# A change to a kernel

A Trainium2 kernel in Tile for eight cores. Each change is traced through the code before it is run; then its result is given, and at the end why.

## The reference

~~~python
import numpy as np
import jax
import jax.numpy as jnp
def _softmax(x, axis=-1):
    return jax.nn.softmax(x, axis=axis)
def _gelu(x):
    return jax.nn.gelu(x, approximate=True)
def _silu(x):
    return jax.nn.silu(x)
def _sigmoid(x):
    return jax.nn.sigmoid(x)
def _layernorm(x, axis=-1, eps=1e-05):
    m = jnp.mean(x, axis=axis, keepdims=True)
    v = jnp.var(x, axis=axis, keepdims=True)
    return (x - m) / jnp.sqrt(v + eps)
def _scatter_add(tgt, idx, src, axis=0):
    return tgt.at[idx].add(src)
def _segment_sum(src, seg, n):
    return jax.ops.segment_sum(src, seg, n)
kernel_name = 'mk_rec_standalone_d1_rec_r8_39ea29'
def setup_float32(seed: int=0):
    np.random.seed(seed)
    _w = jnp.asarray
    def _rec_inputs():
        import jax
        import jax.numpy as jnp
        _rk = jax.random.key(0)
        r_features = jax.random.uniform(jax.random.fold_in(_rk, 1), (512, 2, 5128), jnp.float32, 0.0, 1)
        r_stm = 0.00782532 + 1.00527 * jax.random.normal(jax.random.fold_in(_rk, 2), (512, 2, 1), jnp.float32)
        return (r_features, r_stm)
    r_features, r_stm = _rec_inputs()
    def _L0_rec_setup():
        import jax, jax.numpy as jnp
        import numpy as np
        B, P, NUM_FEATURES, M = (512, 2, 5128, 512)
        key = jax.random.key(0)
        ks = jax.random.split(key, 8)
        return {'features': jax.random.uniform(ks[0], (B, P, NUM_FEATURES), dtype=jnp.float32), 'stm': jax.random.normal(ks[1], (B, P, 1), dtype=jnp.float32), 'W_ft': jax.random.normal(ks[2], (M, NUM_FEATURES), dtype=jnp.float32) * 0.01, 'b_ft': jax.random.normal(ks[3], (M,), dtype=jnp.float32) * 0.01, 'W1': jax.random.normal(ks[4], (32, 2 * M), dtype=jnp.float32) * 0.05, 'b1': jax.random.normal(ks[5], (32,), dtype=jnp.float32) * 0.05, 'W2': jax.random.normal(ks[6], (1, 32), dtype=jnp.float32) * 0.1, 'b2': jax.random.normal(ks[7], (1,), dtype=jnp.float32) * 0.1}
    _L0_rec_all = _L0_rec_setup()
    _L0_rec_in = {k: v for k, v in _L0_rec_all.items() if k in ('W_ft', 'b_ft', 'W1', 'b1', 'W2', 'b2')}
    del _L0_rec_all
    return {'r_features': r_features, 'r_stm': r_stm, 'L0_rec_W_ft': _L0_rec_in['W_ft'], 'L0_rec_b_ft': _L0_rec_in['b_ft'], 'L0_rec_W1': _L0_rec_in['W1'], 'L0_rec_b1': _L0_rec_in['b1'], 'L0_rec_W2': _L0_rec_in['W2'], 'L0_rec_b2': _L0_rec_in['b2']}
def reference_float32(r_features, r_stm, L0_rec_W_ft, L0_rec_b_ft, L0_rec_W1, L0_rec_b1, L0_rec_W2, L0_rec_b2):
    import jax
    import jax.numpy as jnp
    def _L0_rec_ref(features, stm, W_ft, b_ft, W1, b1, W2, b2):
        import jax, jax.numpy as jnp
        import numpy as np
        B, P, NUM_FEATURES, M = (512, 2, 5128, 512)
        w = jnp.einsum('bpf,mf->bpm', features, W_ft) + b_ft
        accumulator = stm * w
        l1_x = jnp.clip(accumulator, 0.0, 1.0).reshape(features.shape[0], -1)
        l2_x = jnp.clip(l1_x @ W1.T + b1, 0.0, 1.0)
        return l2_x @ W2.T + b2
    y = _L0_rec_ref(r_features, r_stm, L0_rec_W_ft, L0_rec_b_ft, L0_rec_W1, L0_rec_b1, L0_rec_W2, L0_rec_b2)
    return y
_drawn_inputs = setup_float32
def setup_float32(seed=0):
    import zlib
    import numpy as np
    out = dict(_drawn_inputs(seed))
    spreads = {}
    factors = {'L0_rec_b_ft': 2.8}
    for name, (base, spread) in spreads.items():
        noise = np.random.default_rng([zlib.crc32(name.encode()), seed]).standard_normal(out[name].shape)
        drawn = base * np.exp(spread * noise) if base else spread * noise
        out[name] = jnp.asarray(drawn.astype(out[name].dtype))
    for name, factor in factors.items():
        out[name] = (out[name] * factor).astype(out[name].dtype)
    return out
def setup_inputs():
    return {k: jnp.asarray(v).astype(jnp.bfloat16) for k, v in setup_float32(0).items()}
def reference(**inputs):
    out = reference_float32(**{k: v.astype(jnp.float32) for k, v in inputs.items()})
    return jax.tree.map(lambda v: v.astype(jnp.bfloat16), out)
~~~

## The kernel

This version passes the check below.

~~~python
from concourse import bass, mybir
from concourse.libnrt import (
    PhysicalAddress,
    get_dma_mask_from_physical,
    logical_to_physical_core_id,
)
from concourse.masks import make_identity
CHIP = 8
NODE = 128
AX = ("core_a", "core_b", "hbm")
KT = 5
FS = 641
PAIRS = [("A", 4), ("B", 6), ("C", 2)]
STEP = {2 * _j + _s: (_n, _q, _s) for _j, (_n, _q) in enumerate(PAIRS) for _s in range(2)}
STEP[6] = ("s", 1, 0)
def input_shard_spec():
    return {
        "L0_rec_W_ft": (None, AX),
        "r_stm": (AX, None, None),
    }
def _mask(src, dst, n):
    free = get_dma_mask_from_physical(src, dst)
    eng = [e for e in range(16) if free >> e & 1][:n]
    return sum(1 << e for e in eng), len(eng)
def kernel(tc, ins, outs):
    nc = tc.nc
    bf = mybir.dt.bfloat16
    f32 = mybir.dt.float32
    A = mybir.AluOpType
    ET = mybir.EngineType
    RELU = mybir.ActivationFunctionType.Relu
    COPY = mybir.ActivationFunctionType.Copy
    X, W = ins["r_features"], ins["L0_rec_W_ft"]
    Xr = X[:, :, :].rearrange("b p f -> (b p) f")
    out = outs[0]
    with (
        tc.sbuf_pool(name="s", bufs=1) as pool,
        tc.psum_pool(name="ring", bufs=4) as ring,
        tc.psum_pool(name="pone", bufs=1) as pone,
    ):
        wn = pool.tile([128, 4, FS], bf, name="wn")
        xn = [pool.tile([128, 640], bf, name=f"xn{s}") for s in range(2)]
        xp = {n: pool.tile([128, 8, 160], bf, name=f"xp{n}") for n in "BC"}
        xb = pool.tile([128, 4, 160], bf, name="xb")
        xo = pool.tile([128, 640], bf, name="xo")
        wt = pool.tile([128, KT, 512], bf, name="wt")
        xtc = pool.tile([128, KT, 256], bf, name="xtc")
        xt = {i: pool.tile([128, KT, 128], bf, name=f"xt{i}") for i in (0, 1, 2, 3, 6, 7)}
        xt |= {4 + s: xtc[:, :, 128 * s : 128 * s + 128] for s in range(2)}
        part = [pool.tile([128, 512], bf, name=f"part{s}") for s in range(6)]
        part += [pool.tile([128, 256], bf, name=f"part6{h}") for h in range(2)]
        recv = {f"{n}{j}": pool.tile([128, 512], bf, name=f"recv{n}{j}") for n, _ in PAIRS for j in range(2)}
        recv |= {f"s{h}": pool.tile([128, 256], bf, name=f"recvs{h}") for h in range(2)}
        slots = list(recv)
        sums = {n: pool.tile([128, 512], bf, name=f"sum{n}") for n in ("A", "B", "AB", "AC", "all")}
        ident = pool.tile([128, 128], bf, name="ident")
        diag = pool.tile([128, 128], bf, name="diag")
        junk = pool.tile([128, 512], bf, name="junk")
        xlt = pool.tile([9, 128], bf, name="xlt")
        stm_b = pool.tile([9, 128], bf, name="stm_b")
        xl9 = pool.tile([128, 128], bf, name="xl9")
        wl9 = pool.tile([128, 512], bf, name="wl9")
        wlr = pool.tile([1, 512], bf, name="wlr")
        stm_c = pool.tile([128, 1], bf, name="stm_c")
        stm_f = pool.tile([128, 1], f32, name="stm_f")
        w1n = pool.tile([128, 8, 32], bf, name="w1n")
        w1t = pool.tile([128, 8, 32], bf, name="w1t")
        b1r = pool.tile([1, 32], bf, name="b1r")
        b2r = pool.tile([1, 1], bf, name="b2r")
        w2c = pool.tile([32, 1], bf, name="w2c")
        ones = pool.tile([1, 64], bf, name="ones")
        warm = pool.tile([1, 64], bf, name="warm")
        l1 = [pool.tile([128, 128], bf, name=f"l1{h}") for h in range(4)]
        l2 = pool.tile([32, 64], bf, name="l2")
        res = pool.tile([1, 64], bf, name="res")
        clip = pool.tile([128, 128], f32, name="clip")
        one_c = pool.tile([128, 1], f32, name="one_c")
        gat = pool.tile([1, 8, 64], bf, name="gat")
        bank = [pone.tile([128, 512], f32, name=f"bank{h}") for h in range(4)]
        red = [t[:, 0:128] for t in bank]
        with (
            tc.manual_schedule(engines={ET.PE, ET.DVE, ET.Activation, ET.SP, ET.Pool}),
            tc.collective(
                replica_groups=[list(range(8))],
                shared_outs=[r[:] for r in recv.values()] + [gat[:], wl9[0:8, :]],
                sems=6,
            ) as cc,
        ):
            nc.vector.memset(xlt[:], 1.0)
            nc.vector.memset(junk[:], 0.0)
            make_identity(nc, ident[:])
            def xor(p, s):
                return (p | s) - (p & s)
            def load_w(mb, eng):
                eng.dma_start(out=wn[:, mb, :], in_=W[128 * mb : 128 * mb + 128, :])
            load_w(0, nc.scalar)
            load_w(1, nc.scalar)
            pid = nc.sync.partition_id()
            f0 = pid * FS
            pair = ((pid + 4) & 6) * 128
            def load_a(s):
                nc.sync.dma_start(out=xn[s][:], in_=Xr[bass.ds(pair + 128 * s, 128), bass.ds(f0, 640)])
            load_a(0)
            load_w(2, nc.sync)
            load_w(3, nc.sync)
            load_a(1)
            def quarters(dst, row, n):
                for i in range(4):
                    nc.sync.dma_start(
                        out=dst[32 * i : 32 * i + 32],
                        in_=Xr[bass.ds(row, n), bass.ds(f0 + 160 * i, 160)].rearrange("(j b) c -> b j c", b=32),
                    )
            for n, q in PAIRS[1:]:
                quarters(xp[n], xor(pid & 6, q) * 128, 256)
            quarters(xb, xor(pid, 1) * 128, 128)
            nc.sync.dma_start(out=xo[:], in_=Xr[bass.ds(pid * 128, 128), bass.ds(f0, 640)])
            stm = ins["r_stm"][:, :, :].rearrange("b p o -> (b p o)")
            nc.gpsimd.dma_start(out=wlr[:], in_=W[:, 640:641].rearrange("m o -> o m"))
            nc.sync.dma_start(out=stm_b[:], in_=stm.unsqueeze(0).to_broadcast([9, 128]))
            nc.sync.dma_start(
                out=xlt[0:8, :], in_=Xr[bass.ds(pid * 128, 128), 640 : 8 * FS : FS].rearrange("n r -> r n")
            )
            w1v = ins["L0_rec_W1"][:, :].rearrange("n (c i a) -> i n c a", i=4, a=32)
            for i in range(4):
                nc.sync.dma_start(out=w1n[32 * i : 32 * i + 32], in_=w1v[i])
            nc.sync.dma_start(out=wl9[9:32, :], in_=junk[9:32, :])
            nc.sync.dma_start(out=wl9[8:9, :], in_=ins["L0_rec_b_ft"][:].unsqueeze(0))
            nc.sync.dma_start(out=b1r[:], in_=ins["L0_rec_b1"][:].unsqueeze(0))
            nc.sync.dma_start(out=b2r[:], in_=ins["L0_rec_b2"][:].unsqueeze(0))
            nc.sync.dma_start(out=w2c[:], in_=ins["L0_rec_W2"][:, :].rearrange("o k -> k o"))
            nc.vector.memset(ones[:], 1.0)
            nc.vector.memset(one_c[:], 1.0)
            nc.vector.memset(gat[:], 0.0)
            nc.vector.memset(wl9[32:64, :], 0.0)
            nc.vector.memset(wl9[64:128, :], 0.0)
            nc.vector.memset(xl9[:], 0.0)
            nc.scalar.copy(warm[:], ones[:])
            idle = ring.tile([128, 512], f32, name="acc")
            for w in (512, 512, 512, 512, 256):
                nc.tensor.matmul(idle[:, 0:w], lhsT=junk[:, 0:128], rhs=junk[:, 0:w], start=True, stop=True)
            def transposes(src, dst, spec):
                v = src[:, 0:640].rearrange("p (c k) -> p k c", k=KT)
                for t, ks, copy in spec:
                    t = t[:].bitcast(bf)[:, 0 : 128 * len(ks)].rearrange("p (k c) -> p k c", c=128)
                    for k in ks:
                        nc.tensor.transpose(t[:, k - ks[0], :], v[:, k], ident[:])
                    copy(dst[:, ks[0] : ks[-1] + 1, :], t)
            def wcols(mb):
                return wt[:, :, 128 * mb : 128 * mb + 128]
            def dve_xpose(dst, src):
                v = src.rearrange("p j (a k) -> p k j a", k=KT)
                for k in range(KT):
                    nc.vector.transpose(dst[:, k, :], v[:, k])
            def acc():
                return ring.tile([128, 512], f32, name="acc")
            def mm(a, i, lo=0, hi=512):
                for k in range(KT):
                    nc.tensor.matmul(a, lhsT=xt[i][:, k, :], rhs=wt[:, k, lo:hi], start=k == 0, stop=k == KT - 1)
            def into_red(src, lo, dg, mb, last=False):
                nc.tensor.matmul(
                    red[mb], lhsT=src[:, lo : lo + 128], rhs=dg, start=False, stop=last, skip_group_check=True
                )
            sem = {n: cc.sems[{"A": 0, "B": 0, "C": 1 + (n == "C1")}.get(n[0], 3 + (n == "s1"))] for n in slots}
            cnt = {}
            def send(steps):
                for arm in tc.SwitchCoreId([ET.Pool], n=2 * NODE):
                    par = arm.node_id_4 & 1
                    rank = arm.logical % CHIP
                    base = arm.logical % NODE - rank
                    src = arm.pa.phys % NODE
                    for i in steps:
                        n, q, s = STEP[min(i, 6)]
                        if n == "s":
                            to, slot = rank ^ 1, f"s{i - 6}"
                        else:
                            to, slot = ((rank & 6) ^ q) + s, f"{n}{rank & 1}"
                        dst = logical_to_physical_core_id(base + to, par, trn_type="TRN2")
                        pa = PhysicalAddress.from_phys(dst)
                        mask, cnt[slot] = _mask(src, dst, 8 if q & 4 else 16)
                        cc.remote_dma(
                            recv[slot][:], part[i][:], remote_sem=sem[slot],
                            pid=pa.pnc, routing_id=pa.rid, dma_engine_mask=mask,
                        )
            def arrived(*names):
                cc.wait_inc(sem[names[0]], sum(cnt[n] for n in names), acquire=[recv[n][:] for n in names])
            def add(dst, x, y):
                nc.vector.tensor_tensor(dst[:], x[:], y[:], op=A.add)
            vcopy, scopy = nc.vector.tensor_copy, nc.scalar.copy
            lo, hi, full = range(0, 2), range(2, 5), range(0, 5)
            transposes(wn[:, 0, :], wcols(0), [(bank[0], full, vcopy)])
            transposes(wn[:, 1, :], wcols(1), [(bank[1], full, scopy)])
            transposes(xn[0], xt[0], [(bank[3], lo, scopy), (bank[2], hi, vcopy)])
            transposes(wn[:, 2, :], wcols(2), [(bank[0], full, vcopy)])
            transposes(wn[:, 3, :], wcols(3), [(bank[1], lo, scopy), (bank[3], hi, vcopy)])
            a = acc()
            mm(a[:, 0:256], 0, 0, 256)
            transposes(xn[1], xt[1], [(bank[2], lo, scopy), (bank[0], hi, vcopy)])
            mm(a[:, 256:512], 0, 256, 512)
            nc.scalar.copy(part[0][:], a[:])
            cc.remote_dma_broadcast_einops(
                wl9[0:8, :], wlr[:], remote_sem=cc.sems[0], repeat="R p f -> S (R p) f"
            )
            nc.gpsimd.dma_start(out=stm_c[:], in_=stm.unsqueeze(1))
            for i in (2, 3):
                dve_xpose(xt[i], xp["B"][:, 4 * i - 8 : 4 * i - 4, :])
            dve_xpose(xtc, xp["C"][:])
            for i in range(1, 4):
                a = acc()
                mm(a[:], i)
                nc.scalar.copy(part[i][:], a[:])
            dve_xpose(xt[6], xb[:])
            for i in range(4, 6):
                a = acc()
                mm(a[:], i)
                nc.scalar.copy(part[i][:], a[:])
                if i == 4:
                    nc.scalar.copy(stm_f[:], stm_c[:])
                    nc.scalar.activation(diag[:], ident[:], COPY, scale=stm_f[:, 0:1])
            v = xo[:].rearrange("p (c k) -> p k c", k=KT)
            for k in range(KT):
                t = bank[k // 4][:, 128 * (k % 4) : 128 * (k % 4) + 128]
                nc.tensor.matmul(t, lhsT=v[:, k], rhs=diag[:], start=True, stop=True)
            scopy(xt[7][:, 0:4, :], bank[0][:].rearrange("p (k c) -> p k c", c=128))
            scopy(xt[7][:, 4, :], bank[1][:, 0:128])
            for h in range(2):
                a = acc()
                mm(a[:, 0:256], 6, 256 * h, 256 * h + 256)
                nc.scalar.copy(part[6 + h][:], a[:, 0:256])
            send(range(8))
            first = ("A0", "A1", "B0", "B1")
            cc.wait_inc(
                sem["A0"], 16 + sum(cnt[n] for n in first), acquire=[recv[n][:] for n in first] + [wl9[0:8, :]]
            )
            for n in ("C0", "C1", "s0", "s1"):
                arrived(n)
            for t in part[4:]:
                nc.gpsimd.memset(t[0:1, 0:1], 0.0)
            add(sums["A"], recv["A0"], recv["A1"])
            add(sums["B"], recv["B0"], recv["B1"])
            add(sums["AB"], sums["A"], sums["B"])
            nc.vector.tensor_tensor(xl9[0:9, :], xlt[:], stm_b[:], op=A.mult)
            add(sums["AC"], sums["AB"], recv["C0"])
            for h in range(2):
                c = slice(256 * h, 256 * h + 256)
                nc.vector.tensor_tensor(sums["all"][:, c], sums["AC"][:, c], recv[f"s{h}"][:], op=A.add)
            nc.vector.transpose(w1t[:].rearrange("p c n -> p (c n)"), w1n[:].rearrange("p c n -> p (c n)"))
            ps2 = acc()[0:32, 0:64]
            ps3 = acc()[0:1, 0:64]
            def own(mb, ks):
                for k in ks:
                    nc.tensor.matmul(
                        red[mb], lhsT=wt[:, k, 128 * mb : 128 * mb + 128], rhs=xt[7][:, k, :],
                        start=k == 0, stop=False, skip_group_check=True,
                    )
            def received(mb):
                into_red(recv["C1"], 128 * mb, diag[:], mb)
                into_red(sums["all"], 128 * mb, diag[:], mb, True)
                if mb == 0:
                    nc.scalar.activation(clip[:], red[mb], RELU, bias=one_c[:], scale=-1.0)
                    nc.scalar.activation(l1[mb][:], clip[:], RELU, bias=one_c[:], scale=-1.0)
                else:
                    nc.vector.tensor_scalar(l1[mb][:], red[mb], 0.0, 1.0, op0=A.max, op1=A.min)
            def layer1(mb):
                for p in range(2):
                    nc.tensor.matmul(
                        ps2, lhsT=w1t[:, 4 * p + mb, :], rhs=l1[mb][:, p::2],
                        start=False, stop=(mb == 3 and p == 1),
                    )
            for mb in range(3):
                own(mb, full)
            for mb in range(3):
                into_red(wl9, 128 * mb, xl9[:], mb)
            own(3, range(0, 3))
            for mb in range(3):
                received(mb)
            own(3, range(3, 5))
            into_red(wl9, 384, xl9[:], 3)
            received(3)
            nc.tensor.matmul(ps2, lhsT=b1r[:], rhs=ones[:], start=True, stop=False)
            nc.tensor.matmul(ps3, lhsT=b2r[:], rhs=ones[:], start=True, stop=False)
            for mb in (1, 2, 0, 3):
                layer1(mb)
            nc.vector.tensor_scalar(l2[:], ps2, 0.0, 1.0, op0=A.max, op1=A.min)
            nc.tensor.matmul(ps3, lhsT=w2c[:], rhs=l2[:], start=False, stop=True)
            nc.vector.tensor_copy(res[:], ps3)
            for arm in tc.SwitchCoreId([ET.Pool], n=2 * NODE):
                par = arm.node_id_4 & 1
                rank = arm.logical % CHIP
                base = arm.logical % NODE - rank
                dst = logical_to_physical_core_id(base, par, trn_type="TRN2")
                pa = PhysicalAddress.from_phys(dst)
                mask, n = _mask(arm.pa.phys % NODE, dst, 16)
                mask &= -mask
                cc.remote_dma(
                    gat[:, rank, :], res[:], remote_sem=cc.sems[5],
                    pid=pa.pnc, routing_id=pa.rid, dma_engine_mask=mask,
                )
            for arm in tc.SwitchCoreId([ET.Pool], n=2 * NODE):
                if arm.logical % CHIP == 0:
                    cc.wait_inc(cc.sems[5], 8, acquire=[gat[:]])
        nc.sync.dma_start(out=out[:, :].rearrange("(x n) o -> x (n o)", x=1), in_=gat[:].rearrange("p r n -> p (r n)"))
~~~

## The check

Each version is built for the chip and then run in the instruction-level simulator with its race detector on. The run must end, and the outputs must be finite and agree with the reference within bounds. A version can fail by a data race, a semaphore race, a deadlock, NaN or inf, wrong values, a read of memory that it has not written, or a refusal by the build. The simulator fills memory that was never written with NaN and refuses most reads of bytes that still belong to an earlier tile. Tile gives a tile its slot at its first write; tiles of one tag take their slots in the order in which the code first writes them, while other ready work may be reordered; a deadlock over slots is found when the kernel is built.

## Change 1, to the kernel above

~~~diff
--- before.py
+++ after.py
@@ -66,16 +66,18 @@
         w1n = pool.tile([128, 8, 32], bf, name="w1n")
         w1t = pool.tile([128, 8, 32], bf, name="w1t")
         b1r = pool.tile([1, 32], bf, name="b1r")
-        b2r = pool.tile([1, 1], bf, name="b2r")
-        w2c = pool.tile([32, 1], bf, name="w2c")
+        b2r = pool.tile([64, 1], bf, name="b2r")
+        b2f = pool.tile([64, 1], f32, name="b2f")
+        w2c = pool.tile([64, 32], bf, name="w2c")
         ones = pool.tile([1, 64], bf, name="ones")
         warm = pool.tile([1, 64], bf, name="warm")
         l1 = [pool.tile([128, 128], bf, name=f"l1{h}") for h in range(4)]
-        l2 = pool.tile([32, 64], bf, name="l2")
-        res = pool.tile([1, 64], bf, name="res")
+        l2 = pool.tile([64, 32], f32, name="l2")
+        l2w = pool.tile([64, 32], f32, name="l2w")
+        res = pool.tile([64, 1], bf, name="res")
         clip = pool.tile([128, 128], f32, name="clip")
         one_c = pool.tile([128, 1], f32, name="one_c")
-        gat = pool.tile([1, 8, 64], bf, name="gat")
+        gat = nc.dram_tensor("gat", [8, 64], bf)
         bank = [pone.tile([128, 512], f32, name=f"bank{h}") for h in range(4)]
         red = [t[:, 0:128] for t in bank]
         with (
@@ -126,11 +128,10 @@
             nc.sync.dma_start(out=wl9[9:32, :], in_=junk[9:32, :])
             nc.sync.dma_start(out=wl9[8:9, :], in_=ins["L0_rec_b_ft"][:].unsqueeze(0))
             nc.sync.dma_start(out=b1r[:], in_=ins["L0_rec_b1"][:].unsqueeze(0))
-            nc.sync.dma_start(out=b2r[:], in_=ins["L0_rec_b2"][:].unsqueeze(0))
-            nc.sync.dma_start(out=w2c[:], in_=ins["L0_rec_W2"][:, :].rearrange("o k -> k o"))
+            nc.sync.dma_start(out=b2r[:], in_=ins["L0_rec_b2"][:].unsqueeze(0).to_broadcast([64, 1]))
+            nc.sync.dma_start(out=w2c[:], in_=ins["L0_rec_W2"][:, :].to_broadcast([64, 32]))
             nc.vector.memset(ones[:], 1.0)
             nc.vector.memset(one_c[:], 1.0)
-            nc.vector.memset(gat[:], 0.0)
             nc.vector.memset(wl9[32:64, :], 0.0)
             nc.vector.memset(wl9[64:128, :], 0.0)
             nc.vector.memset(xl9[:], 0.0)
@@ -240,12 +241,12 @@
             add(sums["AB"], sums["A"], sums["B"])
             nc.vector.tensor_tensor(xl9[0:9, :], xlt[:], stm_b[:], op=A.mult)
             add(sums["AC"], sums["AB"], recv["C0"])
+            nc.vector.tensor_copy(b2f[:], b2r[:])
             for h in range(2):
                 c = slice(256 * h, 256 * h + 256)
                 nc.vector.tensor_tensor(sums["all"][:, c], sums["AC"][:, c], recv[f"s{h}"][:], op=A.add)
             nc.vector.transpose(w1t[:].rearrange("p c n -> p (c n)"), w1n[:].rearrange("p c n -> p (c n)"))
-            ps2 = acc()[0:32, 0:64]
-            ps3 = acc()[0:1, 0:64]
+            ps2 = acc()[0:64, 0:32]
             def own(mb, ks):
                 for k in ks:
                     nc.tensor.matmul(
@@ -263,7 +264,7 @@
             def layer1(mb):
                 for p in range(2):
                     nc.tensor.matmul(
-                        ps2, lhsT=w1t[:, 4 * p + mb, :], rhs=l1[mb][:, p::2],
+                        ps2, lhsT=l1[mb][:, p::2], rhs=w1t[:, 4 * p + mb, :],
                         start=False, stop=(mb == 3 and p == 1),
                     )
             for mb in range(3):
@@ -276,13 +277,14 @@
             own(3, range(3, 5))
             into_red(wl9, 384, xl9[:], 3)
             received(3)
-            nc.tensor.matmul(ps2, lhsT=b1r[:], rhs=ones[:], start=True, stop=False)
-            nc.tensor.matmul(ps3, lhsT=b2r[:], rhs=ones[:], start=True, stop=False)
+            nc.tensor.matmul(ps2, lhsT=ones[:], rhs=b1r[:], start=True, stop=False)
             for mb in (1, 2, 0, 3):
                 layer1(mb)
             nc.vector.tensor_scalar(l2[:], ps2, 0.0, 1.0, op0=A.max, op1=A.min)
-            nc.tensor.matmul(ps3, lhsT=w2c[:], rhs=l2[:], start=False, stop=True)
-            nc.vector.tensor_copy(res[:], ps3)
+            with nc.allow_low_precision("one rounding of a product summed in f32"):
+                nc.vector.tensor_tensor_reduce(
+                    l2w[:], l2[:], w2c[:], scale=1.0, scalar=b2f[:, 0:1], op0=A.mult, op1=A.add, accum_out=res[:]
+                )
             for arm in tc.SwitchCoreId([ET.Pool], n=2 * NODE):
                 par = arm.node_id_4 & 1
                 rank = arm.logical % CHIP
@@ -290,12 +292,11 @@
                 dst = logical_to_physical_core_id(base, par, trn_type="TRN2")
                 pa = PhysicalAddress.from_phys(dst)
                 mask, n = _mask(arm.pa.phys % NODE, dst, 16)
-                mask &= -mask
                 cc.remote_dma(
-                    gat[:, rank, :], res[:], remote_sem=cc.sems[5],
+                    gat[rank : rank + 1, :].rearrange("o n -> n o"), res[:], remote_sem=cc.sems[5],
                     pid=pa.pnc, routing_id=pa.rid, dma_engine_mask=mask,
                 )
             for arm in tc.SwitchCoreId([ET.Pool], n=2 * NODE):
                 if arm.logical % CHIP == 0:
-                    cc.wait_inc(cc.sems[5], 8, acquire=[gat[:]])
-        nc.sync.dma_start(out=out[:, :].rearrange("(x n) o -> x (n o)", x=1), in_=gat[:].rearrange("p r n -> p (r n)"))
+                    cc.wait_inc(cc.sems[5], 8 * n, acquire=[gat[:]])
+        nc.sync.dma_start(out=out[:, :].rearrange("(x n) o -> x (n o)", x=1), in_=gat[:, :].rearrange("r n -> (r n)").unsqueeze(0))
~~~

### Trace

1. The diff in order.
- Tiles: `b2r` becomes [64,1], `b2f` [64,1] f32 is new, `w2c` becomes [64,32], `l2` and the new `l2w` are [64,32] f32, and `res` becomes [64,1] bf16.
- `gat` moves from an SBUF tile to `nc.dram_tensor("gat", [8, 64], bf)`.
- The `b2r` and `w2c` loads broadcast to 64 partitions, and the memset of `gat` goes.
- A DVE copy `b2r` → `b2f` is added.
- `ps2` becomes [64,32], and the ring tile `ps3` goes.
- `layer1` and the bias matmul swap operands.
- Layer 2 becomes `tensor_tensor_reduce` into `res`.
- The gather writes a DRAM row on all masked engines, and the wait becomes `8 * n`.
- The output DMA reads DRAM.

2. Loads. `b_2` is [1]. `unsqueeze(0)` gives [1,1], broadcast to [64,1]. `W2` is [1,32], broadcast to [64,32]. A source may repeat under the Trainium skill's DMA rules; only a repeating destination is harmful. Both destinations are written in full on SP before any reader in the code, and the reads are under the same names. This closes.

3. `b2f`. `nc.vector.tensor_copy(b2f[:], b2r[:])` covers 64 partitions, f32 from bf16, both in SBUF. Its DVE neighbours are `add(sums["AC"], ...)` and the two `sums["all"]` halves, neither of which touches these bytes. It stands before the reduce that reads `b2f[:, 0:1]`. It closes.

4. Layer 1 shapes. `l1[mb][:, p::2]` is [128,64], `w1t[:, 4*p+mb, :]` is [128,32].
- With `lhsT=l1`, the product is [64,32], K=128, the shape of `ps2`.
- Trip mb=1, p=0: even columns are rows (b, perspective 0), paired with chunk 1.
- Trip mb=0, p=1: chunk 4 goes with odd columns, rows of perspective 1.
- Last trip mb=3, p=1: chunk 7, `stop=True`.

The index p chooses both the column parity and the half of W1, as before. The value is the transpose of the earlier one: batch on partitions, the 32 units on the free axis.

5. Bias and accumulation. `lhsT=ones[:]` is [1,64], `rhs=b1r[:]` is [1,32], so every batch row receives `b1`. It has `start=True` and comes first. Output rows 0-63 are quadrants 0 and 1, columns 0-31. The eight later matmuls name the same rows and columns, so all find the bit set by the first one. Does another group share the bank? `ps3` is gone and ring tiles are separate banks, four in the ring and four in `pone`, eight in all. The group is alone and sums correctly.

6. Ring order. The acc tiles before are `idle`, the first `a`, then i=1..3, i=4..5 and two halves: nine in all. `ps2` is the tenth, in slot 1 of 0..3, after tile 5 (i=4). That tile's reader, `nc.scalar.copy(part[4]...)`, comes earlier in the code than the first write of `ps2`. One tile fewer only relaxes the ring.

7. Clip and reduce. `l2[:]` in f32 takes max 0, min 1 of `ps2`; one PSUM input is legal. The reduce reads `l2` (f32) and `w2c` (bf16), both from partition 0 in SBUF, multiplies, and adds along 32 free elements starting from `b2f[:, 0:1]`. The reduction is along the free axis, which DVE can do. `l2w` receives the products, `res` one rounded value per batch row. The bf16 accumulator output is inside `nc.allow_low_precision(...)`, so that refusal is met. Numerically this keeps `l2` in f32, closer to the reference than before. The write of `l2` followed at once by its read on DVE needs a semaphore by the Trainium skill's VectorE page; the tiles are tracked, so Tile emits it, as it does for every other DVE pair here.

8. Gather shape. `gat[rank : rank + 1, :].rearrange("o n -> n o")` is [64,1], like `res`. For rank 0 it covers elements 0-63, rank 3 elements 192-255, rank 7 elements 448-511. No two ranks overlap. Element b of row r is batch 64·r+b; each rank holds 128 rows, or 64 batches. The flat read `r n` gives the output order. The slowest dim is 64, a multiple of 16, so sixteen engines can each take four rows.

9. Count. Formerly `mask &= -mask` left one engine, eight senders, wait 8. Now each sender raises `len(eng)`, at most 16. `n` leaks from the last arm: is it the same for all eight senders, rank 0 to itself included? If all have 16, the sum is 128 and `8 * n` is 128. `send` uses the same leak through `cnt[slot]` and caps only `q & 4` at 8. The mask function's lines are left out, so equality across ranks is not shown and cannot be denied. Only `cc.sems[5]` is involved, used nowhere else: indices 0 to 4 serve the others.

10. Removed memset. Who writes `gat` on ranks 1..7? All eight sends go to rank 0, `dst = logical_to_physical_core_id(base, ...)`, and the wait runs only under `arm.logical % CHIP == 0`. The final DMA runs on every core. On rank 0 all 512 elements are written before the wait ends, if the count of step 9 is right; on the other ranks the DRAM was never written and stale bytes are copied to their `out`. Before, those ranks output zeros, which cannot agree with the reference, so the compared result must be rank 0's. What remains is whether a mere DMA copy of unwritten DRAM on another rank is reported. No printed line settles it; no arithmetic there consumes it.

11. Ordering on rank 0. `acquire=[gat[:]]` names the whole DRAM tensor, and the SP read stands after it in the code. `gat[:]` is also in `shared_outs`. With the memset gone, no local write on rank 0 can cross an arriving remote write.

12. Weighing. Layers 1 and 2 are algebraically right and legal, and the reduction meets the precision check. The riskiest new access is the output DMA from `gat` on ranks 1..7; on the compared rank it is closed by `cc.wait_inc(cc.sems[5], 8 * n, acquire=[gat[:]])`, if the count of step 9 is right. The second risk is unequal engine counts. Neither follows as a fault from the printed lines, so a pass is the likelier forecast, with unwritten DRAM as the main doubt.

Verdict before the run: it passes the check (chance of passing: 57 in 100).

### Result

The version produced NaN or inf.

~~~text
concourse.bass_interp.WorkerFailure: Worker process crashed during simulation: 2 (exit code 1), 3 (exit code 1), 4 (exit code 1), 5 (exit code 1), 6 (exit code 1), 7 (exit code 1), 8 (exit code 1)
Worker 2 raised bass_rust.NonfiniteError: gat has 512 nan elements, 100%
(The other workers' errors are in this exception's `raised`, and on stderr.)
~~~

## Trying a fix

Step 10 found it. The message's `gat`, 512 NaN elements, 100%, is the never-written [8, 64] tensor on receivers of nothing. Workers 2 to 8 are likely ranks 1 to 7. The deleted `nc.vector.memset(gat[:], 0.0)` set it off; every core needs a local zero fill before the collective's writes.

~~~diff
--- before.py
+++ after.py
@@ -131,4 +131,5 @@
             nc.sync.dma_start(out=b2r[:], in_=ins["L0_rec_b2"][:].unsqueeze(0).to_broadcast([64, 1]))
             nc.sync.dma_start(out=w2c[:], in_=ins["L0_rec_W2"][:, :].to_broadcast([64, 32]))
+            nc.sync.dma_start(out=gat[:, :], in_=junk[0:8, 0:64])
             nc.vector.memset(ones[:], 1.0)
             nc.vector.memset(one_c[:], 1.0)
~~~

`junk` is already zero, and [8, 64] fills all 512 elements on every core, so ranks 1 to 7 copy zeros. The new risk is on rank 0: the local DMA must land before any row arrives. It stands where the old memset stood, ahead of every send, and `gat[:]` is in `shared_outs`. No SBUF space is added. The engine count behind `8 * n`, which the NaN may have hidden, is the remaining doubt. Chance of passing: 76 in 100.

The patched version failed with a data race.

~~~text
concourse.bass_interp.WorkerRaceCondition: Worker process crashed during simulation: 1 (exit code 1)
Worker 1 raised bass_rust.RaceCondition: Multi-core race on gat: prior op issued by core 0, current op issued by core 0 (detected on core 0)
WRITE(gat) without proper synchronization with prior op WRITE(gat) that updates DMAHW6_88 to 64, but this WRITE only waited on DMAHW6_88 >= 48. The prior op is SDMA packets on HWDGE queue of SP (qSPDynamicHW) engines 0,1,2,3,4,5,6,7 (#28 on engine 0).
Prior Instruction I-214 :  SP DMACopy wait:S[DMAHW6_88]>=48 out=[dt.bfloat16@gat_set:[[64, 8], [1, 64]]] in=[dt.bfloat16@junk_141_set:[[512, 8], [1, 64]]] queue=qSPDynamicHW mode=Copy oob_is_err=True cce_op=AluOpType.bypass single_packet=False ant_dge_precooked=True  update:S[DMAHW6_88]+=16 layer=timed_kernel
[cut]
~~~

### A second try, on top of the first

The NaN is gone, but the first patch fell short: its fill, I-214, makes the message's first WRITE of `gat`. It raises DMAHW6_88 from 48 to 64; the later write, issued by core 0, waited only for 48. The later instruction is cut; it is likely core 0's own send in the gather. Standing before the sends and being in `shared_outs` did not order the fill. Core 0 needs no fill, because the eight sends cover all 512 elements; only ranks 1 to 7 lack data. A repair must give them zeros without a local write to `gat`. Choosing the source of the output per rank does so. On Pool, the blocking wait also precedes the read in queue order. The leaked `n` likewise needs equal senders, so the gather takes the cap of 8 that `send` uses for far pairs.

~~~diff
--- before.py
+++ after.py
@@ -131,5 +131,4 @@
             nc.sync.dma_start(out=b2r[:], in_=ins["L0_rec_b2"][:].unsqueeze(0).to_broadcast([64, 1]))
             nc.sync.dma_start(out=w2c[:], in_=ins["L0_rec_W2"][:, :].to_broadcast([64, 32]))
-            nc.sync.dma_start(out=gat[:, :], in_=junk[0:8, 0:64])
             nc.vector.memset(ones[:], 1.0)
             nc.vector.memset(one_c[:], 1.0)
@@ -293,11 +292,14 @@
                 dst = logical_to_physical_core_id(base, par, trn_type="TRN2")
                 pa = PhysicalAddress.from_phys(dst)
-                mask, n = _mask(arm.pa.phys % NODE, dst, 16)
+                mask, n = _mask(arm.pa.phys % NODE, dst, 8)
                 cc.remote_dma(
                     gat[rank : rank + 1, :].rearrange("o n -> n o"), res[:], remote_sem=cc.sems[5],
                     pid=pa.pnc, routing_id=pa.rid, dma_engine_mask=mask,
                 )
+            flat = out[:, :].rearrange("(x n) o -> x (n o)", x=1)
             for arm in tc.SwitchCoreId([ET.Pool], n=2 * NODE):
                 if arm.logical % CHIP == 0:
-                    cc.wait_inc(cc.sems[5], 8 * n, acquire=[gat[:]])
-        nc.sync.dma_start(out=out[:, :].rearrange("(x n) o -> x (n o)", x=1), in_=gat[:, :].rearrange("r n -> (r n)").unsqueeze(0))
+                    cc.wait_inc(cc.sems[5], 8 * n, acquire=[gat[:]], block_collective=True)
+                    nc.gpsimd.dma_start(out=flat, in_=gat[:, :].rearrange("r n -> (r n)").unsqueeze(0))
+                else:
+                    nc.gpsimd.dma_start(out=flat, in_=junk[0:1, :])
~~~

No core writes its own `gat` locally any more, so the reported pair of writes cannot recur. Ranks 1 to 7 copy 512 zeros from `junk`; rank 0 reads `gat` after the count. With eight engines per sender the total is 64, provided every mask offers eight. The new risks are a plain Pool DMA inside the arms of a switch and the blocking form of the wait there. Both follow stated rules, so a pass is likelier. Chance of passing: 70 in 100.

The patched version passed the check.

The run shows that the NaN is gone once ranks 1 to 7 copy a written source in place of the unwritten `gat`; the patched version was not run on a chip. It cures the fault. The first try's "every core needs a local zero fill" is false: the patched version fills `gat` on none. The second try's "A repair must give them zeros without a local write to `gat`" is too strict: the passing kernel has such a write, and a fill that is complete before any send can land would also serve. The guess at core 0's own send fits the message, which gives the later WRITE to core 0: besides the fill, the gather's send is the only write of `gat` in the code. No run tested `block_collective=True` or the cap of 8 alone. The patch gives up up to eight engines per sender and the output DMA on SP.

## Why change 1 failed

The rule is the check's text: never-written memory holds NaN, and NaN or a read of memory that the version has not written fails it. In the passing kernel `nc.vector.memset(gat[:], 0.0)` made the closing read finite on the ranks that receive nothing. The wait stands under `arm.logical % CHIP == 0`, so it announces no arrivals there, and none come.

The first try brought a second fault of its own. Its rule is that a local write to bytes which remote writes also reach must be ordered against them; here the fill must be complete before they can land. Code order and a place in `shared_outs` did not give the DRAM tensor that order in the run. The change alone had no such pair, since it left no local write to `gat`.

On a chip only the checker objects to the unwritten read: ranks 1 to 7 would copy stale DRAM bytes to outputs that carried mere zeros in the passing kernel.

The trace in hindsight. Step 10 stood at the fault and let it go. It closed with "No printed line settles it; no arithmetic there consumes it". The first half is false; the second is true but beside the point. The check as printed lists "a read of memory that it has not written" among the failures, and it says that the simulator "fills memory that was never written with NaN" and that "the outputs must be finite"; the copy needs no arithmetic to read NaN. Zeros passing on the other ranks shows at most that their values are not compared, not that NaN is allowed there.

Step 9 says the mask function's lines are left out; `_mask` is printed, and only `get_dma_mask_from_physical` is not. Its other doubt, unequal engine counts under `8 * n`, is reported by neither message. The patched version keeps `8 * n` but caps `n` at 8, so whether the cap of 16 was wrong is not shown by any run. Step 12 then rated the certain fault as a doubt.

Step 11 noted that with the memset gone no local write on rank 0 can cross an arriving one. The first try put such a write back, and the race followed.

To carry over. When a change removes the memset of a gather buffer that only one core receives, check which cores still read it afterwards: under this check the copy of an unwritten buffer to an output fails on every other core that reads it, here with NaN in `gat`.
